# A change to a kernel

A Trainium2 kernel in raw Bass. Each change is traced through the code before it is run; then its result is given, and at the end why.

## The inputs

From the reference program:

~~~python
kernel_name = 'mk_xattn_ffn_d1_seqx_r8_2cee23'
~~~

The reference program's inputs, by name, type and shape:

~~~text
x: float32 [128, 64, 128]
ctx_1024: float32 [128, 64, 128]
mask_BxS2_bk0: bool [128, 64]
L0_xattn_Wq: float32 [128, 128]
L0_xattn_bq: float32 [128]
L0_xattn_Wk: float32 [128, 128]
L0_xattn_bk: float32 [128]
L0_xattn_Wv: float32 [128, 128]
L0_xattn_bv: float32 [128]
L0_xattn_Wo: float32 [128, 128]
L0_xattn_bo: float32 [128]
L0_ffn_wg1: float32 [128, 32]
L0_ffn_bg1: float32 [32]
L0_ffn_wg2: float32 [32, 8]
L0_ffn_w_in: float32 [8, 128, 256]
L0_ffn_w_out: float32 [8, 256, 128]
~~~

## The kernel

This version passes the check below. Parts that the changes do not touch are left out, as marked.

~~~python
import math
from contextlib import ExitStack
import numpy as np
import concourse.bass as bass
from concourse import mybir
F32 = mybir.dt.float32
F16 = mybir.dt.float16
U8 = mybir.dt.uint8
U32 = mybir.dt.uint32
ALU = mybir.AluOpType
ACT = mybir.ActivationFunctionType
AX = mybir.AxisListType.X
P = 128
B, L, D = 128, 64, 128
H = 16
DH = D // H
HH = H // 2
E, HID, G = 8, 256, 32
N = B * L
NT = N // P
U = 4
NS = NT // U
# ... lines 23 to 25 left out
assert NEG_A * NEG_B == NEG
EPS = 1e-5
VM = 64
# ... lines 29 to 61 stand in the diff
    angles = np.arange(L, dtype=np.float32)[:, None] * periods[None, :].astype(np.float32)
    return np.stack([np.sin(angles), np.cos(angles)], axis=-1).reshape(L, D).astype(np.float32)
def build(nc, x, ctxT, mask, wqT, bq, wkT, bk, wvT, bv, woT, bo, wg1, bg1, wg2, w_in, w_out, out):
    pe_c = nc.inline_tensor(np.ascontiguousarray(position_encodings().T), name="pe_t")
# ... lines 66 to 69 left out
    spread_c = nc.inline_tensor((NEG_B * np.eye(P)).astype(np.float16), name="mask_spread")
    ones_cols = np.zeros((P, VM), np.float32)
    for p in range(2):
# ... lines 73 to 87 stand in the diff
        def sb(name, shape, dt=F32):
            return ctx.enter_context(nc.sbuf_tensor(name, shape, dt))
        def sem(name):
            return ctx.enter_context(nc.semaphore(name))
# ... lines 92 to 101 left out
        ones_s = sb("ones_s", [P, VM])
# ... lines 103 to 111 stand in the diff
        ctx_k = sb("ctx_k", [P, U * P])
# ... lines 113 to 122 left out
        kx = sb("kx", [P, 2, HH, U * P])
# ... lines 124 to 133 left out
        rows = sb("rows", [P, 3, U, RW])
# ... lines 135 to 141 left out
        pos_all = sb("pos_all", [P, NT, KTOP])
# ... lines 143 to 149 left out
        s_scat = [sem(f"rows_scattered{i}") for i in range(2)]
        s_w = sem("weights_in")
        s_x, s_cx, s_m = ([sem(f"{n}{i}") for i in range(RING)] for n in ("x_loaded", "ctx_loaded", "mask_loaded"))
        (s_zero, s_stat, s_xn, s_cp, s_neg, s_xt, s_xTs, s_k, s_kev, s_q, s_qev, s_v, s_vev, s_kz,
         s_sc, s_bqs, s_max, s_sub, s_exp, s_pt, s_ptev, s_pv, s_xev, s_tq, s_rden, s_norm, s_ont,
         s_ontev, s_y, s_xres, s_res, s_bvb, s_cv, s_cvec, s_r1, s_st1, s_cv_ps, s_va1, s_mh) = (sem(n) for n in (
# ... lines 156 to 162 left out
        s_kx = [sem(f"keys_spread{i}") for i in range(2)]
# ... lines 164 to 196 stand in the diff
            "yb_ready", "expert_rows_paired", "added_to_x1", "out_stored"))
# ... lines 198 to 200 left out
        with nc.Block() as block:
            @block.sync
            def _(sp):
                def load_ctx(s):
                    sp.dma_start(ctx_in[:, s % RING, :], ctxT[:, s * (U * P):(s + 1) * (U * P)]).then_inc(s_cx[s % RING], 16)
                def load_x(s):
                    sp.dma_start(x_all[:, s * U:(s + 1) * U, :], x_r[:, s * U:(s + 1) * U, :]).then_inc(s_x[s % RING], 16)
# ... lines 208 to 225 left out
                sp.wait_ge(s_kev, 1)
                sp.wait_ge(s_kz, 2)
                spread_keys(0)
                sp.wait_ge(s_wg2z, 1)
                for u in range(U):
                    sp.dma_start(bg1_s[u * G:(u + 1) * G, :], bg1.rearrange("(p a) -> p a", a=1)).then_inc(s_w3, 16)
                    sp.dma_start(wg2_s[u * G:(u + 1) * G, u, :], wg2).then_inc(s_w3, 16)
                for dst, src in ((wg1_s[:, :], wg1), (tri_s[:, :], tri_c.ap()),
                                 (run_s[:, :, :].rearrange("p a e -> p (a e)"), region_c.ap()),
                                 (region_s[:, :, :].rearrange("p a e -> p (a e)"), region_c.ap()),
# ... lines 236 to 247 stand in the diff
                load_x(3)
# ... lines 249 to 262 stand in the diff
                        if u == 0 and s + 4 < NS:
# ... lines 264 to 271 stand in the diff
                            spread_keys(par)
# ... lines 273 to 328 stand in the diff
                    pe.wait_ge(s_xn, s + 1)
# ... lines 330 to 370 left out
                def values(t, u):
# ... lines 372 to 482 left out
                pe.wait_ge(s_res, NT - 1)
                pe.wait_ge(s_pos, NS - 2)
                queries_to_rows(NT - 1)
                transpose_rows(NS - 2, 0)
                transpose_o(NT - 1)
                gate_hidden(NS - 2)
# ... lines 489 to 498 stand in the diff
                    pe.wait_ge(s_xb[b % RX], 16 * (b // RX + 1))
                    if b > 1:
                        pe.wait_ge(s_bte, b - 1)
                    for u in range(BT):
                        last = nc.tensor.transpose(TBK[b % 2][:, u * P:(u + 1) * P], xb[:, b % RX, u, 0:D], ident[:, :])
                    last.then_inc(s_bt, 1)
                def up(b):
                    pe.wait_ge(s_wi[b % RX], 16 * (b // RX + 1))
                    pe.wait_ge(s_bte, b + 1)
                    if b > 1:
                        pe.wait_ge(s_gl, b - 1)
                    for c in range(2):
                        last = nc.tensor.matmul(UBK[b % 2][:, c * BLK:(c + 1) * BLK],
                                                wi[:, b % RX, c * P:(c + 1) * P],
                                                xbT[:, b % RH, :], start=True, stop=True)
                    last.then_inc(s_up, 1)
                def down(b, e):
                    pe.wait_ge(s_gl, b + 1)
                    if b > 1:
                        pe.wait_ge(s_yb, b - 1)
                    for u in range(BT):
                        for c in range(2):
                            last = nc.tensor.matmul(DBK[b % 2][:, u * D:(u + 1) * D],
                                                    hb[:, b % RH, c, u * P:(u + 1) * P],
                                                    wo[:, bass.ds(e, 1), c, :].rearrange("p e d -> p (e d)"),
                                                    start=(c == 0), stop=(c == 1))
                    last.then_inc(s_dn, 1)
                def last_gates(b):
                    if b == 0:
                        pe.wait_ge(s_res, NT)
                        gate_logits(NS - 2)
                    if b == 2:
                        pe.wait_ge(s_rge, NS - 1)
                        transpose_rows(NS - 1, 2)
                        pe.wait_ge(s_lsh, NS - 1)
                        rank_tokens(NS - 2)
                    if b == 4:
                        gate_hidden(NS - 1)
                    if b == 6:
                        pe.wait_ge(s_pos, NS - 1)
                        gate_logits(NS - 1)
                    if b == 8:
                        pe.wait_ge(s_lsh, NS)
                        rank_tokens(NS - 1)
                pe.wait_ge(s_wo, 16)
                pe.wait_ge(s_exp, 2 * NT)
# ... lines 545 to 559 stand in the diff
                    act.wait_ge(s_k, s + 1)
# ... lines 561 to 596 left out
                def ln2_norm(r, ir, par):
                    if runs(r, 2) and par < 2:
                        act.wait_ge(s_scat[par], 16 * KTOP * U * ir)
                    act.wait_ge(s_r2, r + 1)
# ... lines 601 to 606 stand in the diff
                k_evac(0, 0)
# ... lines 608 to 615 left out
                act.wait_ge(s_w3, 16 * NW3)
# ... lines 617 to 675 left out
                def last_gates(b):
                    if b == 0:
                        gate_exp(NS - 2)
                        ln2_norm(NS - 1, NS // 2 - 1, 2)
                    if b == 2:
                        xt2_evac(NS - 1)
                    if b == 4:
                        gate_gelu(NS - 1)
                    if b == 6:
                        gate_exp(NS - 1)
# ... lines 686 to 695 left out
            def _(dve):
# ... lines 697 to 786 left out
                def write_gates(r, ir, par):
                    if runs(r, 2) and par < 2:
                        dve.wait_ge(s_scat[par], 16 * KTOP * U * ir)
                    nc.vector.tensor_tensor(rows[:, par, :, D:D + E], sel16[:, :, :], probs[:, :, :], ALU.mult
# ... lines 791 to 797 stand in the diff
                    dve.wait_ge(s_pch, 6 * r + 1)
                    nc.vector.tensor_tensor(run, YB[:, 288 + U * E:288 + (U + 1) * E], run, ALU.add
                                            ).then_inc(s_pch, 1)
                def positions(r, par):
                    dve.wait_ge(s_pch, 6 * r + 2)
                    nc.vector.tensor_tensor(rank[:, :, :], rank[:, :, :], sel16[:, :, :], ALU.mult).then_inc(s_pch, 1)
                    dve.wait_ge(s_pch, 6 * r + 3)
                    first, second = (pos_all[:, r * U:(r + 1) * U, k] for k in range(KTOP))
                    nc.vector.reduce_max(first, rank[:, :, :], AX).then_inc(s_pch, 1)
# ... lines 807 to 891 stand in the diff
# ... lines 892 to 896 left out
                dve.wait_ge(s_w, 16 * NW)
                nc.vector.tensor_scalar(bq_scaled[:, :], bq_s[:, :], SCALE, None, ALU.mult).then_inc(s_bqs, 1)
                x_evac(0)
                dve.wait_ge(s_w2, 16 * NW2)
# ... lines 901 to 915 left out
                def body(s, i, par):
                    for u in range(U):
# ... lines 918 to 944 left out
                        elif u == 3:
# ... lines 946 to 960 stand in the diff
# ... lines 961 to 996 left out
                def last_gates(b):
# ... lines 998 to 1009 left out
                    if b == 9:
                        experts_of_blocks(PARTS - 1)
                    if b == 10:
                        rows_of_blocks(PARTS - 1)
# ... lines 1014 to 1025 stand in the diff
                        dve.wait_ge(s_yb, b - RH + 1)
                    nc.vector.tensor_tensor(gtmp[:, :, :], xb[:, b % RX, :, D:D + E],
                                            expert_oh[:, b:b + 1, :].broadcast_to([P, BT, E]), ALU.mult
# ... lines 1029 to 1062 stand in the diff
                    pool.wait_ge(s_cx[s % RING], 16 * (s // RING + 1))
                    if s:
                        pool.wait_ge(s_k, s)
                    nc.gpsimd.tensor_tensor(ctx_k[:, :].rearrange("p (b k) -> p b k", k=L),
                                            ctx_in[:, s % RING, :].rearrange("p (b k) -> p b k", k=L), pe_s[:, :].unsqueeze(1).broadcast_to([P, 2 * U, L]),
                                            ALU.add).then_inc(s_cp, 1)
                def rstd_1(s):
# ... lines 1070 to 1072 left out
                    nc.gpsimd.tensor_tensor(var1[:, :], mv1[:, :, 1], eps_s[:, :], ALU.add).then_inc(s_va1, 1)
                    nc.gpsimd.tensor_tensor(shift1[:, :], mv1[:, :, 0], minus_one[:, :], ALU.mult).then_inc(s_va1, 1)
# ... lines 1075 to 1108 left out
                def rows_complete(r):
                    pool.wait_ge(s_gate, r + 1)
                    pool.wait_ge(s_xn2, r + 1)
                    pool.wait_ge(s_pos, r + 1)
                def scatter_rows(buf, tiles):
                    for u in tiles:
                        for k in range(KTOP):
                            nc.gpsimd.indirect_dma_start(
                                out=rows_d, out_offset=bass.IndirectOffsetOnAxis(ap=pos[:, buf, k, u:u + 1], axis=0),
                                in_=rows[:, buf, u, :], in_offset=None).then_inc(s_scat[min(buf, 1)], 16)
                def body(s, i, par):
                    for u in range(U):
# ... lines 1121 to 1137 left out
                        if u == 3 and runs(s, 0, NS - 4):
# ... lines 1139 to 1141 left out
                                pool.wait_ge(s_norm, s * U + 2)
# ... lines 1143 to 1171 stand in the diff
    import concourse.bacc as bacc
# ... lines 1173 to 1195 left out
~~~

## The check

Each version is built for the chip and then run in the instruction-level simulator with its race detector on. The run must end, and the outputs must be finite and agree with the reference within bounds. A version can fail by a data race, a semaphore race, a deadlock, NaN or inf, wrong values, a read of memory that it has not written, or a refusal by the build. The simulator fills memory that was never written with NaN and refuses most reads of bytes that still belong to an earlier tile.

## Change 1, to the kernel above

~~~diff
--- before.py
+++ after.py
@@ -29,33 +29,43 @@
 J = H // 2
 KTOP = 2
 PARTS = 2
-SP_ = NS // PARTS
-TP = N // PARTS
+SPS = (13, 3)
+FIRST = (0, 13)
+TPS = tuple(n * U * P for n in SPS)
 BT = 2
 BLK = BT * P
-REG = TP + BLK
-NBP = (KTOP * TP + E * (BLK - 1)) // BLK
-NB = PARTS * NBP
-RW = D + E
+REGS = tuple(n + BLK for n in TPS)
+NBS = tuple((KTOP * n + E * (BLK - 1)) // BLK for n in TPS)
+OB = (0, NBS[0])
+NBM = max(NBS)
+NB = sum(NBS)
+IDLE = E - 1
+assert sum(SPS) == NS and all(nb - KTOP * n // BLK <= IDLE for nb, n in zip(NBS, TPS))
+BASE = (0, E * REGS[0] + IDLE * BLK)
+ROWS = BASE[1] + E * REGS[1] + IDLE * BLK
+TA = TPS[0]
+RW = D + E + 2
+POSW, TOKW = D + E, D + E + 1
 CH = 9
 RING = 5
 GB = 3
-assert NBP % GB == 0
-NG = NB // GB
+GROUPS = [(p, b, min(GB, OB[p] + NBS[p] - b)) for p in range(PARTS) for b in range(OB[p], OB[p] + NBS[p], GB)]
 RX = 2 * GB
 RH = 3
-RY = 2
+RY = 20
+assert NBS[1] <= RY
+RL = 2 * HH // KTOP
 RG = 6
-TILES = NT // PARTS
-def gathered_by():
-    done, out = 0.0, []
-    for t in range(NT):
-        done = max(done, (t // TILES + 1) * NBP + 3.0) + 2.7 / BT
-        out.append(math.ceil(done) + 1)
-    return out
-GATHERED_BY = gathered_by()
+TB0 = SPS[0] * U
+TB = SPS[1] * U
 LAST_TABLE = 12
-assert LAST_TABLE + RX + 1 < (PARTS - 1) * NBP
+SCATTER_BETWEEN = (4, 10)
+def part_of(s):
+    return 0 if s < SPS[0] else 1
+def dispatch_buffer(s):
+    return 2 if s == NS - 1 else s % 2
+def dispatches(p, i):
+    return sum(min(dispatch_buffer(s), 1) == i for s in range(FIRST[p] + SPS[p]))
 def position_encodings():
     half = D // 2
     periods = np.float32(1.0) / np.float32(10000.0) ** (np.arange(half, dtype=np.float32) / np.float32(half))
@@ -73,15 +83,23 @@
         ones_cols[p * L:(p + 1) * L, 4 * DH + p] = 1.0
     ones_c = nc.inline_tensor(ones_cols, name="value_ones")
     tri_c = nc.inline_tensor((np.arange(P)[:, None] < np.arange(P)[None, :]).astype(np.float16), name="before")
-    region_c = nc.inline_tensor(np.tile(np.arange(PARTS * E, dtype=np.float32) * REG, (P, 1)), name="region")
-    blocks_c = nc.inline_tensor(np.tile(np.repeat(np.arange(NBP, dtype=np.float32), E), (P, 1)), name="block_numbers")
+    region_starts = np.array([BASE[p] + e * REGS[p] for p in range(PARTS) for e in range(E)], np.float32)
+    region_c = nc.inline_tensor(np.tile(region_starts, (P, 1)), name="region")
+    blocks_c = nc.inline_tensor(np.tile(np.repeat(np.arange(NBM, dtype=np.float32), E), (P, 1)), name="block_numbers")
     block_rows_c = nc.inline_tensor(
-        np.tile(np.repeat(np.arange(NBP, dtype=np.float32) * BLK, E), (P, 1)), name="block_rows")
+        np.tile(np.repeat(np.arange(NBM, dtype=np.float32) * BLK, E), (P, 1)), name="block_rows")
     up_to_c = nc.inline_tensor(np.tile(np.tril(np.ones((E, E), np.float32)).reshape(-1), (P, 1)), name="experts_up_to")
     experts_c = nc.inline_tensor(np.tile(np.arange(E, dtype=np.float32), (P, 1)), name="expert_numbers")
-    pad_c = nc.inline_tensor(np.zeros((BLK, RW), np.float32), name="padding_rows")
-    rows_d = nc.dram_tensor("routed_rows", [PARTS * E * REG, RW], F32, kind="Internal").ap()
-    y_d = [nc.dram_tensor(f"expert_rows{p}", [NBP * BLK, D], F32, kind="Internal").ap() for p in range(PARTS)]
+    padding = np.zeros(((E + IDLE) * BLK, RW), np.float32)
+    padding[:, POSW] = -1.0
+    padding[:, TOKW] = TA + np.arange((E + IDLE) * BLK)
+    pad_c = nc.inline_tensor(padding, name="padding_rows")
+    in_block_c = nc.inline_tensor(np.arange(BLK, dtype=np.float32).reshape(P, BT), name="row_in_block")
+    tile_no, row_no = np.arange(NT)[None, :], np.arange(P)[:, None]
+    token_c = nc.inline_tensor((tile_no // U * (U * P) + row_no * U + tile_no % U).astype(np.float32), name="token_rows")
+    rows_d = nc.dram_tensor("routed_rows", [ROWS, RW], F32, kind="Internal").ap()
+    tok_d = nc.dram_tensor("expert_rows_by_token", [KTOP * TA + (E + IDLE) * BLK, D], F32, kind="Internal").ap()
+    y_d = nc.dram_tensor("expert_rows", [NBS[1] * BLK, D], F32, kind="Internal").ap()
     x_r = x.rearrange("(t p) d -> p t d", p=P)
     out_r = out.rearrange("(t p) d -> p t d", p=P)
     with ExitStack() as ctx:
@@ -103,9 +121,9 @@
         wg1_s, bg1_s, wg2_s = sb("wg1_s", [D, G]), sb("bg1_s", [P, 1]), sb("wg2_s", [P, U, E])
         tri_s, ones16 = sb("tri_s", [P, P], F16), sb("ones16", [P, P], F16)
         run_s, region_s = sb("run_s", [P, PARTS, E]), sb("region_s", [P, PARTS, E])
-        blocks_s, experts_s = sb("blocks_s", [P, NBP, E]), sb("experts_s", [P, E])
-        block_rows, up_to = sb("block_rows_s", [P, NBP, E]), sb("up_to_s", [P, E, E])
-        pad_s = sb("pad_s", [P, BT, RW])
+        blocks_s, experts_s = sb("blocks_s", [P, NBM, E]), sb("experts_s", [P, E])
+        block_rows, up_to = sb("block_rows_s", [P, NBM, E]), sb("up_to_s", [P, E, E])
+        in_block, token_rows = sb("in_block", [P, BT]), sb("token_rows_s", [P, NT])
         x_all = sb("x_all", [P, NT, D])
         ctx_in = sb("ctx_in", [P, RING, U * P])
         mask_in = sb("mask_in", [P, RING, U, L], U8)
@@ -164,33 +182,39 @@
         KXD = 16 * 2 * HH
         s_wg2z = sem("wg2_zeroed")
         s_w2, s_w3 = sem("attention_constants_in"), sem("routing_constants_in")
-        NW, NW2, NW3 = 6, 7, 8 + 2 * U
+        NW, NW2, NW3 = 6, 7, 10 + 2 * U
         count = sb("count", [P, E])
         blocks_of, ends = sb("blocks_of", [P, E]), sb("ends", [P, E])
         up_to_x = sb("up_to_x", [P, E, E])
-        past, skipped = sb("past", [P, NBP, E]), sb("skipped", [P, NBP, E])
-        of_block, start_of = sb("of_block", [P, NBP]), sb("start_of", [P, NBP])
-        active, row_f = sb("active", [P, NBP]), sb("row_f", [P, NBP])
+        past, skipped = sb("past", [P, NBM, E]), sb("skipped", [P, NBM, E])
+        of_block, start_of = sb("of_block", [P, NBM]), sb("start_of", [P, NBM])
+        active, row_f = sb("active", [P, NBM]), sb("row_f", [P, NBM])
         expert_oh = sb("expert_oh", [P, NB, E])
         table = sb("table", [P, NB, 2], U32)
         tails = sb("tails", [P, PARTS, E], U32)
         delta, step = sb("delta", [P, E]), sb("step", [P, PARTS, E])
-        beyond = sb("beyond", [P, TILES * KTOP, E])
-        moved = sb("moved", [P, TILES * KTOP])
-        y_row = sb("y_row", [P, NT, KTOP], U32)
+        block_start = sb("block_start", [P, NBS[0]])
+        beyond = sb("beyond", [P, TB * KTOP, E])
+        moved = sb("moved", [P, TB * KTOP])
+        y_row = sb("y_row", [P, TB, KTOP], U32)
         wi, wo = sb("wi", [P, RX, HID]), sb("wo", [P, E, 2, D])
         xb = sb("xb", [P, RX, BT, RW])
         xbT = sb("xbT", [P, RH, BLK])
         hb = sb("hb", [P, RH, 2, BLK])
         gtmp, gate = sb("gtmp", [P, BT, E]), sb("gate", [P, RH, BT])
-        yb = sb("yb", [P, RY, GB, BT, D])
+        yb = sb("yb", [P, RY, BT, D])
+        slot, token_row = sb("slot", [P, BT]), sb("token_row", [P, RY, BT], U32)
+        y_in = kx[:, :, :, :].rearrange("p a (l k) (u d) -> p (a l) k u d", k=KTOP, d=D)
         gathered = sb("gathered", [P, RG, KTOP, D])
         s_tab, s_tabd, s_tails, s_tail, s_wo, s_step, s_yrow, s_rowch = (sem(n) for n in (
-            "table_chain", "table_ready", "tails_ready", "padding_loaded_and_stored", "w_out_loaded",
+            "table_chain", "table_ready", "tails_ready", "padding_stored", "w_out_loaded",
             "steps_ready", "y_rows_ready", "y_row_chain"))
         s_xb = [sem(f"rows_loaded{i}") for i in range(RX)]
         s_wi = [sem(f"w_in_loaded{i}") for i in range(RX)]
-        s_yst = [sem(f"y_stored{i}") for i in range(RY)]
+        s_ysc = [sem(f"expert_rows_scattered{i}") for i in range(RY)]
+        s_yl = [sem(f"expert_rows_loaded{i}") for i in range(RL)]
+        s_yst, s_slot, s_tok, s_both, s_sum = (sem(n) for n in (
+            "y_stored", "slot_found", "token_rows_ready", "first_expert_added", "both_experts_added"))
         s_ga = [sem(f"gathered{i}") for i in range(RG)]
         (s_bt, s_bte, s_up, s_gl, s_dn, s_gm, s_gt, s_yb, s_pair, s_added, s_out) = (sem(n) for n in (
             "block_transposed", "xbT_ready", "up_in_psum", "gelu_ready", "down_in_psum", "gate_masked", "gate_picked",
@@ -236,12 +260,16 @@
                                  (blocks_s[:, :, :].rearrange("p b e -> p (b e)"), blocks_c.ap()),
                                  (experts_s[:, :], experts_c.ap()),
                                  (block_rows[:, :, :].rearrange("p b e -> p (b e)"), block_rows_c.ap()),
-                                 (up_to[:, :, :].rearrange("p a b -> p (a b)"), up_to_c.ap())):
+                                 (up_to[:, :, :].rearrange("p a b -> p (a b)"), up_to_c.ap()),
+                                 (in_block[:, :], in_block_c.ap()), (token_rows[:, :], token_c.ap())):
                     sp.dma_start(dst, src).then_inc(s_w3, 16)
                 load_ctx(2)
                 load_x(2)
                 load_mask(2)
-                sp.dma_start(pad_s[:, :, :], pad_c.ap().rearrange("(u p) w -> p u w", p=P)).then_inc(s_tail, 16)
+                for p in range(PARTS):
+                    idle = BASE[p] + E * REGS[p]
+                    sp.dma_start(rows_d[idle:idle + IDLE * BLK, :], pad_c.ap()[E * BLK:(E + IDLE) * BLK, :]
+                                 ).then_inc(s_tail, 16)
                 sp.wait_ge(s_kev, 2)
                 spread_keys(1)
                 load_ctx(3)
@@ -249,14 +277,14 @@
                 load_mask(3)
                 sp.dma_start(wo[:, :, :, :].rearrange("p e c d -> p (e c) d"),
                              w_out.rearrange("e (c p) d -> p (e c) d", p=P)).then_inc(s_wo, 16)
-                sp.wait_ge(s_tail, 16)
+                sp.wait_ge(s_tail, 16 * PARTS)
                 def pad_regions(p):
                     sp.wait_ge(s_tails, p + 1)
                     for e in range(E):
-                        first = (p * E + e) * REG
+                        first = BASE[p] + e * REGS[p]
                         at = nc.values_load(tails[0:1, p, e:e + 1], engines=[mybir.EngineType.SP], min_val=first,
-                                            max_val=first + TP)
-                        sp.dma_start(rows_d[bass.ds(at, BLK), :].rearrange("(p u) w -> p u w", u=BT), pad_s[:, :, :]
+                                            max_val=first + TPS[p])
+                        sp.dma_start(rows_d[bass.ds(at, BLK), :], pad_c.ap()[e * BLK:(e + 1) * BLK, :]
                                      ).then_inc(s_tail, 16)
                 def body(s, i, par):
                     for u in range(U):
@@ -264,8 +292,8 @@
                             load_ctx(s + 4)
                             load_x(s + 4)
                             load_mask(s + 4)
-                        if u == 1 and s >= SP_ + 2 and (s - 2) % SP_ == 0:
-                            pad_regions((s - 2) // SP_ - 1)
+                        if u == 1 and s == SPS[0] + 2:
+                            pad_regions(0)
                         if u == 3 and s < NS - 2:
                             sp.wait_ge(s_kev, s + 3)
                             sp.wait_ge(s_sc, 8 * s + 8)
@@ -273,56 +301,73 @@
                 for s in range(NS):
                     body(s, s // 2, s % 2)
                 def load_group(g):
-                    p = g * GB // NBP
-                    if g * GB % NBP == 0:
+                    p, first, n = GROUPS[g]
+                    if first == OB[p]:
                         sp.wait_ge(s_tabd, p + 1)
                     _, values = nc.values_load_multi_w_load_instructions(
-                        table[0:1, g * GB:(g + 1) * GB, :].rearrange("p b c -> p (b c)"),
-                        engines=[mybir.EngineType.SP], min_val=0, max_val=PARTS * E * REG - BLK,
+                        table[0:1, first:first + n, :].rearrange("p b c -> p (b c)"),
+                        engines=[mybir.EngineType.SP], min_val=0, max_val=ROWS - BLK,
                         skip_runtime_bounds_check_because="made on the chip from block numbers of existing regions")
-                    if g * GB % NBP == 0:
-                        sp.wait_ge(s_tail, 16 + 16 * E * (p + 1))
-                        for par in range(2):
-                            sp.wait_ge(s_scat[par], 16 * KTOP * U * (SP_ // 2) * (p + 1))
-                    for n in range(GB):
-                        b = g * GB + n
+                    if first == OB[p]:
+                        sp.wait_ge(s_tail, 16 * PARTS + 16 * E * (p + 1))
+                        for i in range(2):
+                            sp.wait_ge(s_scat[i], 16 * KTOP * U * dispatches(p, i))
+                    for k in range(n):
+                        b = first + k
                         r = b % RX
-                        at = values[2 * n]
+                        at = values[2 * k]
                         expert = nc.s_assert_within(
-                            values[2 * n + 1], 0, E - 1,
+                            values[2 * k + 1], 0, E - 1,
                             skip_runtime_bounds_check_because="made on the chip, zero for blocks that hold no rows")
                         if b >= RX:
                             sp.wait_ge(s_bt, b - RX + 1)
                             sp.wait_ge(s_gm, b - RX + 1)
+                            sp.wait_ge(s_tok, min(b - RX + 1, NBS[0]))
                         sp.dma_start(xb[:, r, :, :], rows_d[bass.ds(at, BLK), :].rearrange("(p u) w -> p u w", u=BT)
                                      ).then_inc(s_xb[r], 16)
                         if b >= RX:
                             sp.wait_ge(s_up, b - RX + 1)
                         sp.dma_start(wi[:, r, :], w_in[bass.ds(expert, 1), :, :].rearrange("e d h -> d (e h)")
                                      ).then_inc(s_wi[r], 16)
-                def store_group(g):
-                    p, b = g * GB // NBP, g * GB % NBP
-                    sp.wait_ge(s_yb, g * GB + GB)
-                    sp.dma_start(y_d[p][b * BLK:(b + GB) * BLK, :].rearrange("(b p u) d -> p b u d", b=GB, u=BT),
-                                 yb[:, g % RY, :, :, :]).then_inc(s_yst[g % RY], 16)
+                def store_block(b):
+                    sp.wait_ge(s_yb, b + 1)
+                    at = (b - OB[1]) * BLK
+                    sp.dma_start(y_d[at:at + BLK, :].rearrange("(p u) d -> p u d", u=BT), yb[:, b % RY, :, :]
+                                 ).then_inc(s_yst, 16)
+                def load_expert_rows(q):
+                    if q >= RL:
+                        sp.wait_ge(s_sum, q - RL + 1)
+                    for k in range(KTOP):
+                        at = k * TA + q * U * P
+                        sp.dma_start(y_in[:, q % RL, k, :, :],
+                                     tok_d[at:at + U * P, :].rearrange("(p u) d -> p u d", u=U)
+                                     ).then_inc(s_yl[q % RL], 16)
                 def store_tiles(t):
-                    sp.wait_ge(s_added, t + U)
                     sp.dma_start(out_r[:, t:t + U, :], x_all[:, t:t + U, :]).then_inc(s_out, 16)
                 for g in range(2):
                     load_group(g)
-                for g in range(NG):
+                for g in range(len(GROUPS)):
                     if g == LAST_TABLE // GB + 1:
                         pad_regions(PARTS - 1)
-                    if g + 2 < NG:
+                    if g + 2 < len(GROUPS):
                         load_group(g + 2)
-                    store_group(g)
-                    for t in range(0, NT, U):
-                        if GATHERED_BY[t + U - 1] // GB + 1 == g:
-                            store_tiles(t)
-                for t in range(0, NT, U):
-                    if GATHERED_BY[t + U - 1] // GB + 1 >= NG:
-                        store_tiles(t)
-                sp.wait_ge(s_out, 16 * (NT // U))
+                    p, first, n = GROUPS[g]
+                    if p == PARTS - 1:
+                        for b in range(first, first + n):
+                            store_block(b)
+                for i in range(RY):
+                    sp.wait_ge(s_ysc[i], 16 * BT * len(range(i, NBS[0], RY)))
+                for q in range(RL):
+                    load_expert_rows(q)
+                for q in range(SPS[0]):
+                    sp.wait_ge(s_sum, q + 1)
+                    store_tiles(q * U)
+                    if q + RL < SPS[0]:
+                        load_expert_rows(q + RL)
+                for q in range(SPS[1]):
+                    sp.wait_ge(s_added, (q + 1) * U)
+                    store_tiles(TB0 + q * U)
+                sp.wait_ge(s_out, 16 * NS)
             @block.tensor
             def _(pe):
                 def t_x(s):
@@ -489,10 +534,11 @@
                 pe.wait_ge(s_ontev, NT)
                 project_o(NT - 1)
                 def experts_of(g):
-                    if g * GB % NBP == 0:
-                        pe.wait_ge(s_tabd, g * GB // NBP + 1)
+                    p, first, n = GROUPS[g]
+                    if first == OB[p]:
+                        pe.wait_ge(s_tabd, p + 1)
                     _, values = nc.values_load_multi_w_load_instructions(
-                        table[0:1, g * GB:(g + 1) * GB, 1], engines=[mybir.EngineType.PE], min_val=0, max_val=E - 1,
+                        table[0:1, first:first + n, 1], engines=[mybir.EngineType.PE], min_val=0, max_val=E - 1,
                         skip_runtime_bounds_check_because="made on the chip, zero for blocks that hold no rows")
                     return values
                 def transposes(b):
@@ -545,15 +591,15 @@
                 transposes(0)
                 up(0)
                 transposes(1)
-                for b in range(NB):
-                    if b % GB == 0:
-                        experts = experts_of(b // GB)
-                    if b + 1 < NB:
-                        up(b + 1)
-                    if b + 2 < NB:
-                        transposes(b + 2)
-                    down(b, experts[b % GB])
-                    last_gates(b)
+                for g, (p, first, n) in enumerate(GROUPS):
+                    experts = experts_of(g)
+                    for b in range(first, first + n):
+                        if b + 1 < NB:
+                            up(b + 1)
+                        if b + 2 < NB:
+                            transposes(b + 2)
+                        down(b, experts[b - first])
+                        last_gates(b)
             @block.scalar
             def _(act):
                 def k_evac(s, par):
@@ -601,6 +647,8 @@
                     for u in range(U):
                         last = nc.scalar.activation(rows[:, par, u, 0:D], x_all[:, r * U + u, :], ACT.Identity,
                                                     bias=shift2[:, u:u + 1], scale=rstd2[:, u:u + 1])
+                    if part_of(r) == 0:
+                        last = nc.scalar.activation(rows[:, par, :, TOKW], token_rows[:, r * U:(r + 1) * U], ACT.Copy)
                     last.then_inc(s_xn2, 1)
                 ln1_norm(0)
                 act.wait_ge(s_w, 16 * NW)
@@ -791,7 +839,7 @@
                                             ).then_inc(s_gate, 1)
                 def count_tokens(r):
                     dve.wait_ge(s_rank, r + 1)
-                    run = run_s[:, r // SP_, :]
+                    run = run_s[:, part_of(r), :]
                     nc.vector.tensor_tensor(rank[:, :, :], YB[:, 288:288 + U * E].rearrange("p (u e) -> p u e", e=E),
                                             run.unsqueeze(1).broadcast_to([P, U, E]), ALU.add
                                             ).then_inc(s_pch, 1)
@@ -807,85 +855,91 @@
                     nc.vector.reduce_sum(second, rank[:, :, :], AX).then_inc(s_pch, 1)
                     dve.wait_ge(s_pch, 6 * r + 5)
                     nc.vector.tensor_tensor(second, second, first, ALU.subtract).then_inc(s_pch, 1)
+                    if part_of(r) == 0:
+                        nc.vector.tensor_copy(rows[:, par, :, POSW], first)
                     dve.wait_ge(s_pch, 6 * r + 6)
                     nc.vector.tensor_copy(pos[:, par, :, :],
                                           pos_all[:, r * U:(r + 1) * U, :].rearrange("p u k -> p k u")).then_inc(s_pos, 1)
-                def over_blocks(v, n=NBP):
+                def over_blocks(v, n):
                     return v.unsqueeze(1).broadcast_to([P, n, E])
-                def over_experts(v, n=NBP):
+                def over_experts(v, n):
                     return v.unsqueeze(2).broadcast_to([P, n, E])
                 def table_links(n, p):
-                    return 15 * p + n
+                    return 14 * p + n
                 def count_blocks(p):
+                    n = NBS[p]
                     nc.vector.tensor_copy(tails[:, p, :], run_s[:, p, :]).then_inc(s_tails, 1)
                     nc.vector.tensor_tensor(count[:, :], run_s[:, p, :], region_s[:, p, :], ALU.subtract).then_inc(s_tab, 1)
                     dve.wait_ge(s_tab, table_links(1, p))
-                    nc.vector.tensor_tensor(skipped[:, :, :], block_rows[:, :, :], over_blocks(count[:, :]), ALU.is_lt
+                    nc.vector.tensor_tensor(skipped[:, 0:n, :], block_rows[:, 0:n, :], over_blocks(count[:, :], n), ALU.is_lt
                                             ).then_inc(s_tab, 1)
                     dve.wait_ge(s_tab, table_links(2, p))
-                    nc.vector.reduce_sum(blocks_of[:, :], skipped[:, :, :].rearrange("p b e -> p e b"), AX).then_inc(s_tab, 1)
+                    nc.vector.reduce_sum(blocks_of[:, :], skipped[:, 0:n, :].rearrange("p b e -> p e b"), AX
+                                         ).then_inc(s_tab, 1)
                     dve.wait_ge(s_tab, table_links(3, p))
                     nc.vector.tensor_tensor(up_to_x[:, :, :], up_to[:, :, :], over_blocks(blocks_of[:, :], E), ALU.mult
                                             ).then_inc(s_tab, 1)
                 def experts_of_blocks(p):
+                    n = NBS[p]
                     dve.wait_ge(s_tab, table_links(4, p))
                     nc.vector.reduce_sum(ends[:, :], up_to_x[:, :, :], AX).then_inc(s_tab, 1)
                     dve.wait_ge(s_tab, table_links(5, p))
-                    nc.vector.tensor_tensor(past[:, :, :], over_blocks(ends[:, :]), blocks_s[:, :, :], ALU.is_le
+                    nc.vector.tensor_tensor(past[:, 0:n, :], over_blocks(ends[:, :], n), blocks_s[:, 0:n, :], ALU.is_le
                                             ).then_inc(s_tab, 1)
                     dve.wait_ge(s_tab, table_links(6, p))
-                    nc.vector.reduce_sum(of_block[:, :], past[:, :, :], AX).then_inc(s_tab, 1)
-                    nc.vector.tensor_tensor(skipped[:, :, :], past[:, :, :], over_blocks(blocks_of[:, :]), ALU.mult
+                    nc.vector.reduce_sum(of_block[:, 0:n], past[:, 0:n, :], AX).then_inc(s_tab, 1)
+                    nc.vector.tensor_tensor(skipped[:, 0:n, :], past[:, 0:n, :], over_blocks(blocks_of[:, :], n), ALU.mult
                                             ).then_inc(s_tab, 1)
                 def rows_of_blocks(p):
+                    n = NBS[p]
                     dve.wait_ge(s_tab, table_links(8, p))
-                    nc.vector.reduce_sum(start_of[:, :], skipped[:, :, :], AX).then_inc(s_tab, 1)
-                    nc.vector.tensor_scalar(active[:, :], of_block[:, :], float(E), None, ALU.is_lt).then_inc(s_tab, 1)
-                    nc.vector.tensor_scalar(row_f[:, :], of_block[:, :], float(REG), None, ALU.mult).then_inc(s_tab, 1)
+                    nc.vector.reduce_sum(start_of[:, 0:n], skipped[:, 0:n, :], AX).then_inc(s_tab, 1)
+                    nc.vector.tensor_scalar(active[:, 0:n], of_block[:, 0:n], float(E), None, ALU.is_lt).then_inc(s_tab, 1)
+                    nc.vector.tensor_scalar(row_f[:, 0:n], of_block[:, 0:n], float(REGS[p]), None, ALU.mult
+                                            ).then_inc(s_tab, 1)
                     dve.wait_ge(s_tab, table_links(11, p))
-                    nc.vector.tensor_tensor(start_of[:, :], blocks_s[:, :, 0], start_of[:, :], ALU.subtract).then_inc(s_tab, 1)
-                    nc.vector.tensor_tensor(of_block[:, :], of_block[:, :], active[:, :], ALU.mult).then_inc(s_tab, 1)
+                    nc.vector.tensor_tensor(start_of[:, 0:n], blocks_s[:, 0:n, 0], start_of[:, 0:n], ALU.subtract
+                                            ).then_inc(s_tab, 1)
+                    nc.vector.tensor_tensor(of_block[:, 0:n], of_block[:, 0:n], active[:, 0:n], ALU.mult).then_inc(s_tab, 1)
                 def write_table(p):
-                    mine = slice(p * NBP, (p + 1) * NBP)
+                    n = NBS[p]
+                    mine = slice(OB[p], OB[p] + n)
                     dve.wait_ge(s_tab, table_links(13, p))
-                    nc.vector.scalar_tensor_tensor(out=row_f[:, :], in0=start_of[:, :], scalar=float(BLK),
-                                                   in1=row_f[:, :], op0=ALU.mult, op1=ALU.add).then_inc(s_tab, 1)
-                    nc.vector.tensor_copy(table[:, mine, 1], of_block[:, :])
-                    nc.vector.tensor_tensor(expert_oh[:, mine, :], over_blocks(experts_s[:, :]),
-                                            over_experts(of_block[:, :]), ALU.is_equal)
+                    nc.vector.scalar_tensor_tensor(out=row_f[:, 0:n], in0=start_of[:, 0:n], scalar=float(BLK),
+                                                   in1=row_f[:, 0:n], op0=ALU.mult, op1=ALU.add).then_inc(s_tab, 1)
+                    nc.vector.tensor_copy(table[:, mine, 1], of_block[:, 0:n])
+                    nc.vector.tensor_tensor(expert_oh[:, mine, :], over_blocks(experts_s[:, :], n),
+                                            over_experts(of_block[:, 0:n], n), ALU.is_equal)
                     dve.wait_ge(s_tab, table_links(14, p))
-                    nc.vector.scalar_tensor_tensor(out=row_f[:, :], in0=row_f[:, :], scalar=count[:, 0:1],
-                                                   in1=active[:, :], op0=ALU.subtract, op1=ALU.mult).then_inc(s_tab, 1)
-                    dve.wait_ge(s_tab, table_links(15, p))
-                    nc.vector.tensor_tensor(table[:, mine, 0], row_f[:, :], run_s[:, p, 0:1].broadcast_to([P, NBP]),
-                                            ALU.add).then_inc(s_tabd, 1)
+                    base = region_s[:, p, 0:1].broadcast_to([P, n])
+                    if p == 0:
+                        nc.vector.tensor_tensor(block_start[:, :], row_f[:, 0:n], base, ALU.add)
+                    nc.vector.tensor_tensor(table[:, mine, 0], row_f[:, 0:n], base, ALU.add).then_inc(s_tabd, 1)
                 def steps_of_experts(p):
                     nc.vector.tensor_tensor(delta[:, :], ends[:, :], blocks_of[:, :], ALU.subtract).then_inc(s_step, 1)
-                    dve.wait_ge(s_step, 4 * p + 1)
+                    dve.wait_ge(s_step, 1)
                     nc.vector.scalar_tensor_tensor(out=delta[:, :], in0=delta[:, :], scalar=float(BLK),
                                                    in1=region_s[:, p, :], op0=ALU.mult, op1=ALU.subtract).then_inc(s_step, 1)
-                    dve.wait_ge(s_step, 4 * p + 2)
+                    dve.wait_ge(s_step, 2)
                     nc.vector.tensor_tensor(step[:, p, 1:E], delta[:, 1:E], delta[:, 0:E - 1], ALU.subtract
                                             ).then_inc(s_step, 1)
                     nc.vector.tensor_copy(step[:, p, 0:1], delta[:, 0:1]).then_inc(s_step, 1)
                 def number_y_rows(p):
-                    n = TILES * KTOP
-                    at = pos_all[:, p * TILES:(p + 1) * TILES, :].rearrange("p t k -> p (t k)")
-                    dve.wait_ge(s_pos, (p + 1) * SP_)
-                    if p:
-                        dve.wait_ge(s_yrow, p)
+                    n = TB * KTOP
+                    at = pos_all[:, TB0:TB0 + TB, :].rearrange("p t k -> p (t k)")
+                    dve.wait_ge(s_pos, NS)
                     nc.vector.tensor_tensor(beyond[:, :, :], at.unsqueeze(2).broadcast_to([P, n, E]),
                                             region_s[:, p, :].unsqueeze(1).broadcast_to([P, n, E]), ALU.is_ge
                                             ).then_inc(s_rowch, 1)
-                    dve.wait_ge(s_rowch, 3 * p + 1)
-                    dve.wait_ge(s_step, 4 * p + 4)
+                    dve.wait_ge(s_rowch, 1)
+                    dve.wait_ge(s_step, 4)
                     nc.vector.tensor_tensor(beyond[:, :, :], beyond[:, :, :],
                                             step[:, p, :].unsqueeze(1).broadcast_to([P, n, E]), ALU.mult
                                             ).then_inc(s_rowch, 1)
-                    dve.wait_ge(s_rowch, 3 * p + 2)
+                    dve.wait_ge(s_rowch, 2)
                     nc.vector.reduce_sum(moved[:, :], beyond[:, :, :], AX).then_inc(s_rowch, 1)
-                    dve.wait_ge(s_rowch, 3 * p + 3)
-                    nc.vector.tensor_tensor(y_row[:, p * TILES:(p + 1) * TILES, :].rearrange("p t k -> p (t k)"),
+                    dve.wait_ge(s_rowch, 3)
+                    nc.vector.tensor_tensor(y_row[:, :, :].rearrange("p t k -> p (t k)"),
                                             moved[:, :], at, ALU.add).then_inc(s_yrow, 1)
                 nc.vector.memset(kx[:, 0, :, :], 0.0).then_inc(s_kz, 1)
                 nc.vector.memset(wg2_s[:, :, :], 0.0).then_inc(s_wg2z, 1)
@@ -946,15 +1000,14 @@
                             dve.wait_ge(s_ch, (s - 2) * CH + 4)
                         if u == 0 and runs(s, 3):
                             positions(s - 3, 1 - par)
-                            if (s - 2) % SP_ == 0:
-                                count_blocks((s - 2) // SP_ - 1)
-                        if u == 1 and s > SP_ and (s - 2) % SP_ == 0:
-                            experts_of_blocks((s - 2) // SP_ - 1)
-                        if u == 2 and s > SP_ and (s - 2) % SP_ == 0:
-                            rows_of_blocks((s - 2) // SP_ - 1)
-                        if u == 3 and s > SP_ and (s - 2) % SP_ == 0:
-                            write_table((s - 2) // SP_ - 1)
-                            steps_of_experts((s - 2) // SP_ - 1)
+                            if s == SPS[0] + 2:
+                                count_blocks(0)
+                        if u == 1 and s == SPS[0] + 2:
+                            experts_of_blocks(0)
+                        if u == 2 and s == SPS[0] + 2:
+                            rows_of_blocks(0)
+                        if u == 3 and s == SPS[0] + 2:
+                            write_table(0)
                         if u == 1 and ahead:
                             ln1_variance()
                         if u == 2 and runs(s, 1):
@@ -1014,12 +1067,12 @@
                     if b == LAST_TABLE:
                         write_table(PARTS - 1)
                         steps_of_experts(PARTS - 1)
-                    if b > LAST_TABLE and b - LAST_TABLE <= PARTS:
-                        number_y_rows(b - LAST_TABLE - 1)
+                    if b == LAST_TABLE + 1:
+                        number_y_rows(PARTS - 1)
                 def pick_gates(b):
                     dve.wait_ge(s_xb[b % RX], 16 * (b // RX + 1))
-                    if b % NBP == 0:
-                        dve.wait_ge(s_tabd, b // NBP + 1)
+                    if b in OB:
+                        dve.wait_ge(s_tabd, OB.index(b) + 1)
                     if b:
                         dve.wait_ge(s_gt, b)
                     if b >= RH:
@@ -1029,34 +1082,52 @@
                                             ).then_inc(s_gm, 1)
                     dve.wait_ge(s_gm, b + 1)
                     nc.vector.reduce_sum(gate[:, b % RH, :], gtmp[:, :, :], AX).then_inc(s_gt, 1)
+                def buffer_free(b):
+                    if b >= RY:
+                        dve.wait_ge(s_ysc[b % RY], 16 * BT * (b // RY))
+                def number_token_rows(b):
+                    words = xb[:, b % RX, :, :]
+                    if b:
+                        dve.wait_ge(s_tok, b)
+                    nc.vector.scalar_tensor_tensor(out=slot[:, :], in0=words[:, :, POSW], scalar=block_start[:, b:b + 1],
+                                                   in1=in_block[:, :], op0=ALU.subtract, op1=ALU.not_equal
+                                                   ).then_inc(s_slot, 1)
+                    dve.wait_ge(s_slot, b + 1)
+                    nc.vector.scalar_tensor_tensor(out=token_row[:, b % RY, :], in0=slot[:, :], scalar=float(TA),
+                                                   in1=words[:, :, TOKW], op0=ALU.mult, op1=ALU.add).then_inc(s_tok, 1)
                 def gated(b):
                     dve.wait_ge(s_gt, b + 1)
-                    g = b // GB
-                    if g >= RY and b % GB == 0:
-                        dve.wait_ge(s_yst[g % RY], 16 * (g // RY))
                     dve.wait_ge(s_dn, b + 1)
-                    nc.vector.tensor_tensor(yb[:, g % RY, b % GB, :, :],
+                    nc.vector.tensor_tensor(yb[:, b % RY, :, :],
                                             DBK[b % 2][:, 0:BT * D].rearrange("p (u d) -> p u d", d=D),
                                             gate[:, b % RH, :].unsqueeze(2).broadcast_to([P, BT, D]), ALU.mult
                                             ).then_inc(s_yb, 1)
+                def add_loaded(q):
+                    dve.wait_ge(s_yl[q % RL], 16 * KTOP * (q // RL + 1))
+                    tiles = x_all[:, q * U:(q + 1) * U, :]
+                    nc.vector.tensor_tensor(tiles, tiles, y_in[:, q % RL, 0, :, :], ALU.add).then_inc(s_both, 1)
+                    dve.wait_ge(s_both, q + 1)
+                    nc.vector.tensor_tensor(tiles, tiles, y_in[:, q % RL, 1, :, :], ALU.add).then_inc(s_sum, 1)
                 def add_expert_rows(t):
                     g = t % RG
                     dve.wait_ge(s_ga[g], 16 * KTOP * (t // RG + 1))
-                    nc.vector.tensor_tensor(x_all[:, t, :], x_all[:, t, :], gathered[:, g, 0, :], ALU.add
-                                            ).then_inc(s_pair, 1)
+                    tile = x_all[:, TB0 + t, :]
+                    nc.vector.tensor_tensor(tile, tile, gathered[:, g, 0, :], ALU.add).then_inc(s_pair, 1)
                     dve.wait_ge(s_pair, t + 1)
-                    nc.vector.tensor_tensor(x_all[:, t, :], x_all[:, t, :], gathered[:, g, 1, :], ALU.add
-                                            ).then_inc(s_added, 1)
+                    nc.vector.tensor_tensor(tile, tile, gathered[:, g, 1, :], ALU.add).then_inc(s_added, 1)
                 for b in range(NB):
                     pick_gates(b)
+                    buffer_free(b)
+                    if b < NBS[0]:
+                        number_token_rows(b)
                     gated(b)
                     last_gates(b)
-                    for t in range(NT):
-                        if GATHERED_BY[t] == b:
-                            add_expert_rows(t)
-                for t in range(NT):
-                    if GATHERED_BY[t] >= NB:
-                        add_expert_rows(t)
+                for q in range(SPS[0]):
+                    add_loaded(q)
+                    if q >= 4 and q - 4 < TB:
+                        add_expert_rows(q - 4)
+                for t in range(SPS[0] - 4, TB):
+                    add_expert_rows(t)
             @block.gpsimd
             def _(pool):
                 def add_positions(s):
@@ -1143,29 +1214,38 @@
                             add_positions(s + 3)
                 for s in range(NS):
                     body(s, s // 2, s % 2)
+                def scatter_expert_rows(b):
+                    pool.wait_ge(s_tok, b + 1)
+                    pool.wait_ge(s_yb, b + 1)
+                    for u in range(BT):
+                        nc.gpsimd.indirect_dma_start(
+                            out=tok_d, out_offset=bass.IndirectOffsetOnAxis(ap=token_row[:, b % RY, u:u + 1], axis=0),
+                            in_=yb[:, b % RY, u, :], in_offset=None).then_inc(s_ysc[b % RY], 16)
                 rows_complete(NS - 3)
                 scatter_rows(1, range(U - 1))
                 rstd_2(NS - 1)
                 scatter_rows(1, (U - 1,))
-                rows_complete(NS - 2)
-                scatter_rows(0, range(U))
-                pool.wait_ge(s_scat[1], 16 * KTOP * U * (NS // 2 - 1))
-                rows_complete(NS - 1)
-                scatter_rows(2, range(U))
+                for b in range(NBS[0]):
+                    if b == SCATTER_BETWEEN[0]:
+                        rows_complete(NS - 2)
+                        scatter_rows(0, range(U))
+                    if b == SCATTER_BETWEEN[1]:
+                        pool.wait_ge(s_scat[1], 16 * KTOP * U * (NS // 2 - 1))
+                        rows_complete(NS - 1)
+                        scatter_rows(2, range(U))
+                    scatter_expert_rows(b)
                 def gather_tile(t):
                     g = t % RG
-                    if t % TILES == 0:
-                        p = t // TILES
-                        pool.wait_ge(s_yrow, p + 1)
-                        for r in range(RY):
-                            pool.wait_ge(s_yst[r], 16 * len(range(r, (p + 1) * NBP // GB, RY)))
+                    if t == 0:
+                        pool.wait_ge(s_yrow, 1)
+                        pool.wait_ge(s_yst, 16 * NBS[1])
                     if t >= RG:
                         pool.wait_ge(s_added, t - RG + 1)
                     for k in range(KTOP):
                         nc.gpsimd.indirect_dma_start(
-                            out=gathered[:, g, k, :], out_offset=None, in_=y_d[t // TILES],
+                            out=gathered[:, g, k, :], out_offset=None, in_=y_d,
                             in_offset=bass.IndirectOffsetOnAxis(ap=y_row[:, t, k:k + 1], axis=0)).then_inc(s_ga[g], 16)
-                for t in range(NT):
+                for t in range(TB):
                     gather_tile(t)
 def kernel(x, ctx_1024, mask_BxS2_bk0, L0_xattn_Wq, L0_xattn_bq, L0_xattn_Wk, L0_xattn_bk, L0_xattn_Wv, L0_xattn_bv,
            L0_xattn_Wo, L0_xattn_bo, L0_ffn_wg1, L0_ffn_bg1, L0_ffn_wg2, L0_ffn_w_in, L0_ffn_w_out):
~~~

### Trace

1. The hunks, in order.
- Constants: parts of 13 and 3 supertiles, RW from 136 to 138 with columns POSW and TOKW, RY = 20.
- DRAM: `pad_c`, `rows_d`, a new `tok_d`, and `y_d` for part 1 only.
- SBUF: `yb`, `slot`, `token_row`, `block_start`, `in_block`, `token_rows`; `y_in` is a view of `kx`.
- Semaphores `s_ysc`, `s_yl`, `s_yst`, `s_slot`, `s_tok`, `s_both`, `s_sum`.
- SP: idle padding, DRAM-to-DRAM pads, groups of unequal size, block stores, expert-row loads.
- PE: group loop. ACT: TOKW copy. DVE: POSW copy, table for n blocks, token rows, sums. Pool: scatter of expert rows, later dispatches, gathers for 12 tiles.

2. Sizes. TPS = (6656, 1536) and REGS = (6912, 1792). NBS = (15352 // 256, 5112 // 256) = (59, 19), so NB = 78. The assert needs 59 - 52 = 7 and 19 - 12 = 7, both within IDLE = 7. BASE[1] = 55296 + 1792 = 57088 and ROWS = 73216. All are exact in fp32.

3. Does the table still point at valid rows for inactive blocks? `of_block` is 8 there, so `row_f` = 8 * REGS, and `start_of` becomes the idle number, 0 to 6. The sum with `base` lands in the idle area, which the SP fills from `pad_c`. The expert entry is multiplied by `active` and becomes 0. The chain makes 14 increments (count 1, skipped 2, blocks_of 3, up_to_x 4, ends 5, past 6, two to 8, three to 11, two to 13, row_f 14), matching `14 * p + n`. It closes.

4. Token rows. `first` is the larger of two positions. A row at that position gives `POSW - block_start == in_block`, so slot 0 and row TOKW; its partner gives slot 1 and TA + TOKW. Padding has -1, hence slot 1 and 2 * TA + i with i < 3840, inside `tok_d`'s 13312 + 3840 rows. Expert e pads with its own 256 indices, so no scatter repeats an index. `token_c` is s*512 + p*4 + u, which matches `"(p u) d -> p u d"` in `load_expert_rows`. Values agree.

5. Reuse of `yb` and `token_row`. At b = 20 DVE waits for `s_ysc[0]` at 32, two scatters of 16. At b = 59, slot 19, it waits for 64, from blocks 19 and 39. At b = 77, slot 17, it waits for 96, from 17, 37 and 57. Part 1 uses 19 distinct slots, so no store has to free one. `buffer_free` precedes `number_token_rows`, and both buffers are covered.

6. Could the Pool and DVE block each other? Pool stops at block 10 for `rows_complete(NS - 1)`, while DVE depends on Pool only from block 20. PE runs `rank_tokens(NS - 1)` at b = 8 and DVE counts blocks before b = 9. SP reaches `pad_regions(1)` at g = 5, having loaded groups 0 to 6. No cycle appears. `s_yst` gets 19 stores and is awaited at 16 * 19.

7. Semaphore counts over dispatches. `dispatches(0, 1)` is 6, and round 13 also uses `s_scat[1]`. Could round 13 count while round 11 is in flight? `write_gates(13)` waits for 128 * 6 and `rows_complete` waits for `s_gate` 14, so no. Round 14 follows seven rounds on `s_scat[0]` in the same way. Round 15 waits for `s_scat[1]` at 896. NW3 = 18 agrees with eight per-u loads and ten constants.

8. `y_in` over `kx`: 2 * 4 slots, each 2 * 512 floats. SP writes after all `s_ysc` totals, which follow DVE, `s_dn` and PE, so the score reads are over. Slot q - 8 is reused after `s_sum`. Sums wait for 32 * (q // 8 + 1). Ordered.

9. Who writes the new columns of `rows`? The tile is `sb("rows", [P, 3, U, RW])`. `ln2_norm` writes columns 0 to 127 and `write_gates` writes D:D+E, 128 to 135. Column 136 is written only under `if part_of(r) == 0: nc.vector.tensor_copy(rows[:, par, :, POSW], first)`, and 137 only under the same test in `ln2_norm`. `part_of` is 0 for r = 0 to 12. Rounds 0 to 12 fill buffers 0 and 1. Their overwrite is safe, because `ln2_norm` itself waits for `s_scat[par]`, and DVE has passed the same wait in `write_gates` before `positions` runs for that round.

10. Who reads them? `scatter_rows` has `in_=rows[:, buf, u, :]`, all 138 columns. Rounds 13 and 14 use buffers 1 and 0 and carry stale but written values from rounds 11 and 12. Round 15 uses buffer 2: `scatter_rows(2, range(U))` and `ln2_norm(NS - 1, NS // 2 - 1, 2)`. Its part is 1, so neither copy runs, and no other round uses buffer 2. Columns 136 and 137 of `rows[:, 2]` therefore have no printed writer before the scatter reads them. Before the change RW was D + E and every column was filled, so nothing then called for a memset.

11. Does it reach arithmetic? `xb` of part 1 is read at 0:D and D:D+E only, and `number_token_rows` runs for b < 59. The unwritten words travel through `rows_d` and `xb` without entering any output. The fault is thus the read itself, not the numbers.

12. The forecast: values, counters and ordering hold as printed. On every schedule the last dispatch copies two words per row that no printed line writes, and the check names such a read as a failure. What remains open is a left-out fill of `rows`, or a copy that passes unnoticed. The likely first failure is the read of never-written memory in the scatter of round 15.

Verdict before the run: it reads memory that it has not written, or goes out of bounds (chance of passing: 24 in 100).

### Result

The version read memory that it had not written, or went out of bounds.

~~~text
RuntimeError: Attempt to read data for sbuf tensor rows (id: 66) accessed memory that's partially uninitialized
~~~

## Trying a fix

Steps 9 and 10 already found this fault: the tensor `rows` in the message is "partially uninitialized" in columns 136 and 137 of buffer 2. A repair must write `rows[:, 2, :, POSW:RW]` before round 15's scatter; one early memset does so and leaves the per-round copies alone.

~~~diff
--- before.py
+++ after.py
@@ -944,4 +944,5 @@
                 nc.vector.memset(kx[:, 0, :, :], 0.0).then_inc(s_kz, 1)
                 nc.vector.memset(wg2_s[:, :, :], 0.0).then_inc(s_wg2z, 1)
+                nc.vector.memset(rows[:, 2, :, POSW:RW], 0.0)
                 nc.vector.memset(ones16[:, :], 1.0).then_inc(s_zero, 1)
                 nc.vector.memset(two_largest[:, :, :], -2.0).then_inc(s_two, 1)
~~~

The memset fills exactly the two columns of buffer 2 that lack a writer. It precedes, on the same engine, the instructions that raise `s_gate` and `s_pos`, for which the Pool waits in `rows_complete(NS - 1)`, so no new count is needed. Part 1 never uses the two words. The remaining risk is a second fault in the block phase or the expert-row loads, which the first failure may have hidden; counts and reuse there appear to close. Chance of passing: 82 in 100.

The patched version passed the check.

The run confirms that the missing words in buffer 2 were the only failure the check met; the patched version was not run on a chip. The memset cures the fault: it really writes the words and adds no wait. It takes back no part of the change. The other place to mend is the pair of `if part_of(r) == 0:` tests, in `ln2_norm` and `positions`.

## Why change 1 failed

The deciding rule is the check's ban on reading memory that was never written: a transfer counts by the bytes it reads, whether or not arithmetic follows. Before the change `RW` was `D + E`, which `ln2_norm` and `write_gates` fill in every round.

A chip's results should not be harmed: in the printed code only `number_token_rows` computes with the new columns. The DMA would carry leftover SBUF bytes. The failing version on a chip: not run.

The trace in hindsight. The forecast was right, and step 10 decided it. Recounted: 59 and 19 blocks, `ROWS` 73216, 14 table links, waits of 32, 64 and 96, 768 for round 13, and 18 loads on `s_w3` all agree. In step 6, "only from block 20" holds for the Pool's scatters of expert rows alone: the load of block 0, for which DVE waits, already waits through the SP on `s_scat` for the dispatches of rounds 0 to 12. Those come before the Pool's block loop, so the step's conclusion stands. Step 6 leans on left-out lines for where DVE calls `count_blocks` and `write_gates` in the last rounds, and step 9 leans on the left-out order of `positions` against the scatter. Both doubts in step 12, a hidden fill of `rows` and a copy passing unnoticed, are settled by the message. The patched version met no deadlock or race in the simulator.

To carry over. When a row gains columns that only some rounds fill, check every buffer's whole-row transfer, and first a buffer that no filling round has written before, which has no earlier contents to resend.
